# A change to a kernel

A Trainium2 kernel in raw Bass. Each change is traced through the code before it is run; then its result is given, and at the end why.

## The inputs

From the reference program:

~~~python
kernel_name = 'mk_sandwich_d1_jaxref_r4_6f48b5'
~~~

The reference program's inputs, by name, type and shape:

~~~text
L0_attn_x: float32 [4, 1024, 256]
L0_attn_w1: float32 [256, 256]
L0_attn_w2: float32 [256, 256]
L0_attn_w3: float32 [256, 256]
L0_attn_conv_w: float32 [256, 1, 3]
L0_attn_conv_b: float32 [256]
L0_attn_A_w: float32 [512, 256]
L0_attn_A_b: float32 [512]
L0_attn_B_w: float32 [512, 256]
L0_attn_B_b: float32 [512]
L0_attn_C_w: float32 [256, 512]
L0_attn_C_b: float32 [256]
L0_attn_D_w: float32 [256, 256]
L0_attn_D_b: float32 [256]
L0_attn_dl_w: float32 [512, 256]
L0_attn_dl_b: float32 [512]
L0_ffn_ln_gamma: float32 [256]
L0_ffn_ln_beta: float32 [256]
L0_ffn_router_w: float32 [256, 8]
L0_ffn_gate_up_w: float32 [8, 256, 2048]
L0_ffn_down_w: float32 [8, 1024, 256]
L0_ffn_shared_gate_up_w: float32 [256, 512]
L0_ffn_shared_down_w: float32 [256, 256]
~~~

## The kernel

This version passes the check below. Parts that the changes do not touch are left out, as marked.

~~~python
import concourse.bass as bass
from concourse import mybir
from contextlib import ExitStack
F32 = mybir.dt.float32
F32R = mybir.dt.float32r
I32 = mybir.dt.int32
ALU = mybir.AluOpType
ACT = mybir.ActivationFunctionType
AX = mybir.AxisListType
P = 128
B, L, D, H = 4, 1024, 256, 512
E, F, FS, K = 8, 1024, 256, 2
T = B * L
DC, HC, FC, SC = D // P, H // P, F // P, FS // P
HALF = 512
HT = HALF // P
LT = L // P
TT = T // P
# ... lines 19 to 23 left out
DD_AT = C_AT + HC * D
W_COLS = DD_AT + DC * D
W1_AT, W2_AT, W3_AT = 0, DC * D, 2 * DC * D
RT_AT = 3 * DC * D
F_COLS = RT_AT + DC * E
SGU_AT, SDN_AT = 0, DC * 2 * FS
S_COLS = SDN_AT + SC * D
# ... lines 31 to 36 left out
G = 256
GT = G // P
NG = (T * K + E * (G - 1)) // G
CW = 4 * P + D
MAXG = T // G + 1
CAP = T + G
ROW = D + 4
ID, CODE, SECOND, MORE = D, D + 1, D + 2, D + 3
SPARE = E * CAP
WB = E * FC // B
WS = 3
XS = 5
def mixer(nc, x, w_e, w_s, weights, full, consts, shared, xs_dram, x1_dram, acc_dram, fill, w_both, w_full, vec, ident,
          tok_id, pad, zeros, ones, neg_half, tables, group_expert, group_change, group_row, group_code, out):
    with ExitStack() as ctx:
        def sb(name, shape, dt=F32):
            return ctx.enter_context(nc.sbuf_tensor(name, shape, dt))
        def sem(name):
            return ctx.enter_context(nc.semaphore(name))
        w_hi, w_lo = w_both[:, 0:W_COLS], w_both[:, W_COLS:2 * W_COLS]
        x_in = sb("x_in", [P, LT, D])
# ... lines 58 to 72 left out
        xr = sb("xr", [P, HT, D])
        xnt = sb("xnt", [P, XS, DC, HALF])
        w_sh = sb("w_sh", [P, S_COLS])
        n2 = sb("n2", [P, 2, HT, ROW])
# ... lines 77 to 104 left out
        before = sb("before", [P, P])
        slot_round = sb("slot_round", [P, LT, K])
        slot_now = sb("slot_now", [P, 2, HT, K], I32)
        e_raw = sb("e_raw", [P, WS, CW])
        e_high = sb("e_high", [P, WS, CW])
# ... lines 110 to 117 left out
        past = decay[:, 0, 0:(NG + 1) * E].rearrange("p (g e) -> p g e", e=E)
        over = decay[:, 1, 0:E * MAXG].rearrange("p (e j) -> p e j", e=E)
        unused, expert_f, passed_f, row_f, starred = [decay[:, 1, (4 + i) * 48:(4 + i) * 48 + NG + 1] for i in range(5)]
# ... lines 121 to 126 left out
        steps, ends_ready, ends_cleared = sem("plan_steps"), sem("ends_ready"), sem("ends_cleared")
# ... lines 128 to 164 left out
        def free(engine, what):
            if what == "x_ps":
                engine.wait_ge(yn_ready, 2 * B + 1)
            elif what == "gu_ps":
                engine.wait_ge(s_hid, 4 * B)
            elif what == "down_ps":
                engine.wait_ge(s_out, 4 * B)
                engine.wait_ge(slots_ready, B + 2)
            elif what == "xg":
                engine.wait_ge(s_done, 4 * B + 2)
                engine.wait_ge(cv_ready, 2 * B + 2)
            elif what == "gate":
                engine.wait_ge(xs_lo_ready, DC * B)
                engine.wait_ge(plan_ready, 1)
            elif what == "x1":
                engine.wait_ge(x1_stored, 16 + 32 * B)
            elif what == "acc":
                engine.wait_ge(ends_cleared, 16 * (E + 2))
                for i in range(2):
                    for f in range(2):
                        engine.wait_ge(s_stored[i][f], 16 * sum(buf_of(k) == i for k in range(2 * B)))
        flat = lambda v: v.rearrange("p a b -> p (a b)")
        quad = lambda v: v.rearrange("p (a b c) -> p a b c", a=2, b=2)
        ring = [w_both[:, f * 2 * CW:(f + 1) * 2 * CW] for f in range(FC - 2)] + [flat(v[:, :, :])[:, 0:2 * CW] for v in (xs_hi, xs_lo)]
        u_flat, cv_flat, x_flat = flat(u[:, :, :]), flat(cv[:, :, :]), flat(x_in[:, :, :])
        h_flat = [flat(v[:, :, :]) for v in h_hi]
        by_tile = lambda v: v.rearrange("p (t d) -> p t d", d=D)
        acc = [by_tile(flat(xnt[:, k, :, :])) for k in range(XS)] + [by_tile(x_flat[:, k * TC * D:(k + 1) * TC * D]) for k in range(2)]
        acc += [by_tile(flat(s[:, :, :]))]
        homes = (ring, quad(u_flat[:, 0:2 * GT * ROW]), quad(h_flat[0][:, 0:2 * DC * G]), quad(h_flat[0][:, 2 * DC * G:4 * DC * G]),
                 u_flat[:, 2 * GT * ROW:2 * GT * ROW + DC * G].rearrange("p (c g) -> p c g", g=G),
                 cv_flat[:, 0:4 * G].rearrange("p (i g) -> p i g", g=G),
                 h_flat[1][:, 0:4 * G].rearrange("p (i g) -> p i g", g=G), h_flat[1][:, 4 * G:8 * G].rearrange("p (i g) -> p i g", g=G),
                 quad(cv_flat[:, 4 * G:4 * G + 2 * GT * D]), acc, flat(xr[:, :, :]))
        e_sync, e_gpsimd, e_tensor, e_scalar, e_vector = experts(
            nc, ctx, w_s, xs_dram, acc_dram, x1_dram, out, group_expert, group_change, group_row, group_code, vec, ident, neg_half,
            homes, banks, star, free)
        block = ctx.enter_context(nc.Block())
        raw_w = xnt[:, :, :, :].rearrange("p s c l -> p (s c l)")
        y_n = g[:, :, :].rearrange("p c l -> p (c l)").rearrange("p (t d) -> p t d", d=D)
        LINKS = 17 + 2 * K
        UNITS = [(half, j) for half in range(2) for j in range(HC)]
        NU = len(UNITS)
        xt = cv
        counts = banks[5][:, LT * E:(LT + 2) * E]
        hid = [t[:, :, :] for t in (h, delta)]
        sh = [[a_cum[:, :].rearrange("p (t d) -> p t d", d=D), bx[:, :].rearrange("p (t d) -> p t d", d=D)],
              [x_in[:, 0:2, :], x_in[:, 2:4, :]]]
        def round_of(b, half):
            return (b, 0, LT) if b < B - 1 else (b + half, half * HT, HT)
        def hid_of(k):
            return hid[0 if k < B - 1 else k % 2]
        def buf_of(k):
            return 0 if k < B - 1 else k % 2
# ... lines 219 to 222 left out
        ORDER = {
            "sync":
                "n0/0 x0/1 n1/0 x1/1 n2/0 n3/0 n4/0 n5/0 xr0/0 n6/0 n7/0 n8/0 n9/0 n10/0 x0/2 n11/0 n12/0 spare/0 n13/0 n14/0 "
                "x1/2 n15/0 st0/0 n0/1 xr1/0 n1/1 n2/1 sh/0 n3/1 st1/0 n4/1 xr0/1 n5/1 n6/1 n7/1 n8/1 n9/1 n10/1 n11/1 x0/3 n12/1 "
                "n13/1 st0/1 n14/1 n15/1 n0/2 xr1/1 n1/2 n2/2 sh/1 n3/2 n4/2 st1/1 n5/2 x1/3 n6/2 n7/2 n8/2 n9/2 xr0/2 n10/2 "
                "n11/2 n12/2 n13/2 st0/2 n14/2 xr1/2 n15/2 sh/2 n0/3 n1/3 n2/3 n3/3 st1/2 n4/3 n5/3 xr0/3 n6/3 n7/3 n8/3 st0/3 "
                "n9/3 n10/3 xr1/3 n11/3 sh/3 n12/3 rw/3 st1/3 n13/3 sh/4 sh/5 n14/3 n15/3 ww/3 sh/6",
            "tensor":
# ... lines 231 to 242 left out
                "d1.11/3 y1/6 y0/7 y1/7 x0/3 x1/3",
            "scalar":
# ... lines 245 to 265 left out
                "d1.16/3 e0/5 d1.7/3 d1.8/3 w14/3 w15/3 e1/5 s1/6 d1.10/3 e0/6 s0/7 s1/7 e1/6 e0/7 e1/7 x0/3 x1/3",
            "vector":
# ... lines 268 to 285 left out
                "times1/6 clip0/7 d1.11/3 clip1/7 times0/7 times1/7 d1.12/3 x0/3 x1/3",
# ... lines 287 to 302 left out
        def _(sp):
# ... lines 304 to 307 left out
            def passed(semaphore, value):
                sp.wait_ge(semaphore, value)
                sp.sem_inc(sp_seen, 1)
            def rows_of(half):
                return slice(half * HALF, (half + 1) * HALF)
            def load_xr(b, half):
# ... lines 314 to 316 left out
                sp.dma_start(xr[:, :, :], x[b, rows_of(half), :].rearrange("(t p) d -> p t d", p=P)).then_inc(xr_loaded, 16)
            def store_x1(b, half):
                passed(x1_ready, b * 2 + half + 1)
                sp.dma_start(x1_dram[b, rows_of(half), :].rearrange("(t p) d -> p t d", p=P), xr[:, :, :]).then_inc(x1_stored, 16)
            def store_shared(k):
                for f in range(2):
                    rows = slice(k * HALF + f * 2 * P, k * HALF + (f + 1) * 2 * P)
                    sp.wait_ge(s_out, 2 * k + f + 1)
                    sp.dma_start(acc_dram[rows, :].rearrange("(t p) d -> p t d", p=P), sh_of(k)[f]).then_inc(s_stored[buf_of(k)][f], 16)
            def load_raw(c):
                sp.dma_start(e_raw[:, c % WS, :], w_e[c // FC, c % FC, :, :]).then_inc(e_raw_loaded[c % WS], 16)
            def next_chunk(b, n):
# ... lines 329 to 331 left out
                if ahead < B * WB:
# ... lines 333 to 337 left out
                sp.dma_start(to[:, 0:CW], e_high[:, slot, :]).then_inc(e_stored[slot], 16)
                sp.dma_start(to[:, CW:2 * CW], e_raw[:, slot, :]).then_inc(e_stored[slot], 16)
# ... lines 340 to 342 left out
            spare = pad[:, :, :].rearrange("p m d -> p (m d)")
# ... lines 344 to 358 left out
            def spare_rows(b):
                sp.wait_ge(consts_made, 2)
                sp.dma_start(xs_dram[SPARE:SPARE + G, :].rearrange("(p m) d -> p (m d)", p=P), spare).then_inc(ends_cleared, 16)
                sp.wait_ge(start_made, 1)
                sp.dma_start(acc_dram[T:T + G, :].rearrange("(p m) d -> p (m d)", p=P), zeros[:, 0:GT * D]).then_inc(ends_cleared, 16)
# ... lines 364 to 366 left out
            def first_rows(b):
                sp.wait_ge(star_ready, 1)
                sp.wait_ge(cv_ready, 2 * B + 2)
                for half in range(2):
                    sp.wait_ge(scattered[half], (B - 1) * 16 * HT * K)
                rows_of_star(b)
                rows_of_star(b, 1)
            def first_weights(b):
                sp.wait_ge(s_done, 4 * B + 2)
                for i in range(WS):
                    sp.wait_ge(e_stored[i], 32 * ((B * WB - 1 - i) // WS + 1))
                weights_of_star()
            run("sync", {"rw": first_rows, "ww": first_weights, "spare": spare_rows, "x": next_x, "n": lambda b, n: next_chunk(b, n), "xr": load_xr, "st": store_x1,
                         "sh": store_shared})
            sp.wait_ge(ends_ready, 1)
            for e in range(E):
                row = sp.value_load(end_row[0:1, e:e + 1], min_val=e * CAP, max_val=e * CAP + T)
                sp.dma_start(xs_dram[bass.ds(row, G), :].rearrange("(p m) d -> p (m d)", p=P), spare).then_inc(ends_cleared, 16)
            store_shared(2 * B - 1)
            sp.wait_ge(ends_cleared, 16 * (E + 2))
            for half in range(2):
                sp.wait_ge(scattered[half], B * 16 * HT * K)
            sp.wait_ge(plan_ready, 1)
            other_groups()
        @block.tensor
        def _(pe):
            first_turn, all_groups = e_tensor(pe)
            def product(out, hi, lo, x_hi, x_lo, first, last):
                nc.tensor.matmul(out, hi, x_hi, start=first, stop=False)
                nc.tensor.matmul(out, hi, x_lo, start=False, stop=False)
                return nc.tensor.matmul(out, lo, x_hi, start=False, stop=last)
            def full(out, w, x, first, last):
                return nc.tensor.matmul(out, w, x, start=first, stop=last)
            def x_turn(b, n):
# ... lines 401 to 411 left out
            def u_product(b, n):
# ... lines 413 to 417 left out
                for c in range(DC):
                    i = full(banks[n][:, :], W(w_full, W1_AT, c, D, o * P), xt[:, c, cols], c == 0, c == DC - 1)
# ... lines 420 to 450 left out
            def d_stage(b, half, d):
                k = b * 2 + half
                if d in (0, 1):
# ... lines 454 to 462 left out
                    for c in range(DC):
                        product(out, W(w_hi, DD_AT, c, D, o * P), W(w_lo, DD_AT, c, D, o * P),
# ... lines 465 to 467 left out
                    for c in range(HC):
                        i = product(out, W(w_hi, C_AT, c, D, o * P), W(w_lo, C_AT, c, D, o * P),
                                    h_hi[half][:, c, :], h_lo[half][:, c, :], False, c == HC - 1)
                    i.then_inc(s_done, 1)
                if d in (2, 3):
# ... lines 473 to 477 left out
                    for c in range(DC):
                        i = full(banks[6 + o][:, :], W(w_full, W2_AT, c, D, o * P), s[:, c, :], c == 0, c == DC - 1)
                    i.then_inc(g_done, 1)
                if d in (4, 5):
# ... lines 482 to 485 left out
                    for t in ((0, 1), (2, 3))[d - 4]:
                        at = (t % 2) * D
                        out = banks[6 + t // 2][:, at:at + D]
                        toks = slice(t * P, (t + 1) * P)
                        for c in range(DC):
                            full(out, g[:, c, toks], W(w_full, W3_AT, c, D, 0, D), c == 0, False)
# ... lines 492 to 495 left out
                if d in (7, 8):
                    c = d - 7
                    if c == 0:
                        pe.wait_ge(n2_ready, k + 2)
                        pe.wait_ge(slots_ready, b + 1 if b < B - 1 else b + half + 1)
# ... lines 501 to 526 left out
            def sh_gate(k, f):
                if f == 0:
                    pe.wait_ge(w_sh_loaded, 32)
                    pe.wait_ge(u_copied, min(k + 2, B) * 4)
                    pe.wait_ge(bx_ready, min(k + 1, B) * NU + 2)
# ... lines 532 to 539 left out
            def sh_down(k, f):
# ... lines 541 to 543 left out
                for t in range(2):
                    toks = slice((2 * f + t) * P, (2 * f + t + 1) * P)
                    for c in range(SC):
                        i = full(banks[4][:, t * D:(t + 1) * D], hid_of(k)[:, c, toks], W(w_sh, SDN_AT, c, D, 0, D),
# ... lines 548 to 553 left out
        def _(act):
# ... lines 555 to 668 left out
            def w_stage(b, n):
# ... lines 670 to 673 left out
                nc.scalar.activation(e_high[:, (b * WB + n) % WS, :].bitcast(F32R), e_raw[:, (b * WB + n) % WS, :], ACT.Copy).then_inc(e_hi_made, 1)
# ... lines 675 to 678 left out
            def sh_copy(k, f):
# ... lines 680 to 682 left out
                nc.scalar.activation(sh_of(k)[f], banks[4][:, :].rearrange("p (t d) -> p t d", d=D), ACT.Copy).then_inc(s_out, 1)
# ... lines 684 to 688 left out
        def _(dve):
            seeds, first_lo, all_groups = e_vector(dve)
            def moments(source, stats, out, n, order, count, aggregated, all_tiles, var, by, shift, ready):
                for t in range(n):
                    i = nc.vector.bn_stats(stats[:, t, :], source(t))
                i.then_inc(order, 1)
                dve.wait_ge(order, count)
                dve.sem_inc(stats_seen, 1)
                for t in range(n):
                    i = nc.vector.bn_aggr(out[:, t, :], stats[:, t, :])
                i.then_inc(aggregated, 1)
                dve.wait_ge(aggregated, all_tiles)
                nc.vector.tensor_scalar(out[:, :, 0], out[:, :, 0], -1.0, None, ALU.mult)
                nc.vector.tensor_scalar(var, out[:, :, 1], by, shift, ALU.mult, ALU.add).then_inc(ready, 1)
# ... lines 703 to 707 left out
            def bias_sum(b):
# ... lines 709 to 711 left out
                nc.vector.tensor_tensor(cdb[:, :], vec[:, V_CDB:V_CDB + DC], vec[:, V_CDB + DC:V_CDB + 2 * DC],
                                        ALU.add).then_inc(cdb_made, 1)
# ... lines 714 to 718 left out
            def conv_sides(b, o):
                dve.wait_ge(cv0_ready, b * 2 + o + 1)
                nc.vector.scalar_tensor_tensor(out=cv[:, o, :], in0=u[:, o, 0:L],
                                               scalar=vec[:, V_CW + 3 * o:V_CW + 3 * o + 1],
                                               in1=cv[:, o, :], op0=ALU.mult, op1=ALU.add).then_inc(a_order, 1)
                dve.wait_ge(a_order, b * DC + o + 1)
                nc.vector.scalar_tensor_tensor(out=cv[:, o, :], in0=u[:, o, 2:L + 2],
                                               scalar=vec[:, V_CW + 3 * o + 2:V_CW + 3 * o + 3],
                                               in1=cv[:, o, :], op0=ALU.mult, op1=ALU.add).then_inc(cv_ready, 1)
# ... lines 728 to 730 left out
            def delta_unit(b, n):
                half, j = UNITS[n]
                dve.wait_ge(ln_ready, b * NU + n + 1)
                nc.vector.scalar_tensor_tensor(out=delta[:, n % 2, :], in0=banks[n % 2][:, :],
                                               scalar=vec[:, V_DLB + j:V_DLB + j + 1], in1=delta[:, n % 2, :],
                                               op0=ALU.add, op1=ALU.max).then_inc(delta_ready, 1)
            def da_unit(b, n):
# ... lines 738 to 742 left out
                nc.vector.scalar_tensor_tensor(out=decay[:, n % 2, :], in0=banks[2 + n % 2][:, :],
                                               scalar=vec[:, V_AB + j:V_AB + j + 1], in1=delta[:, n % 2, :],
                                               op0=ALU.add, op1=ALU.mult).then_inc(da_ready, 1)
            def acum_unit(b, n):
# ... lines 747 to 754 left out
                nc.vector.tensor_tensor_scan(a_cum[:, :], decay[:, n % 2, :], zeros[:, 0:HALF],
                                             1.0 if first else carry_a[:, j:j + 1], ALU.mult, ALU.add).then_inc(acum_ready, 1)
# ... lines 757 to 759 left out
            def bx_unit(b, n):
# ... lines 761 to 767 left out
                nc.vector.scalar_tensor_tensor(out=bx[:, :], in0=banks[4][:, :],
                                               scalar=vec[:, V_BB + j:V_BB + j + 1], in1=a_cum[:, :],
                                               op0=ALU.add, op1=ALU.mult).then_inc(bx_ready, 1)
            def h_unit(b, n):
# ... lines 772 to 779 left out
                nc.vector.tensor_tensor_scan(h[:, n % 2, :], ones[:, 0:HALF], bx[:, :],
                                             0.0 if first else carry_h[:, j:j + 1], ALU.mult, ALU.add).then_inc(h_ready, 1)
# ... lines 782 to 784 left out
            def d_stage(b, half, d):
# ... lines 786 to 794 left out
                if d == 6:
                    dve.wait_ge(yn_ready, k + 2)
                    dve.wait_ge(xr_loaded, k * 16 + 16)
                    nc.vector.tensor_tensor(xr[:, :, :], xr[:, :, :], y_n[:, :, :], ALU.add).then_inc(x1_ready, 1)
# ... lines 799 to 803 left out
                rows = n2[:, :, :, :].rearrange("p h t c -> p (h t) c")[:, first:first + n, :]
# ... lines 805 to 817 left out
                if d == 11:
# ... lines 819 to 835 left out
                    nc.vector.tensor_reduce(count[:, :], both[:, :, :], AX.X, ALU.add).then_inc(counted, 1)
# ... lines 837 to 844 left out
                    nc.vector.tensor_tensor(rows[:, :, MORE:MORE + 1].rearrange("p t k -> p (t k)"), bests,
                                            totals, ALU.mult)
                    nc.vector.tensor_copy(rows[:, :, ID:ID + 1].rearrange("p t k -> p (t k)").bitcast(I32),
                                          tok_id[:, b * LT + first:b * LT + first + n])
                if d == 12:
                    dve.wait_ge(counts_done, r + 1)
                    link(nc.vector.tensor_tensor(offset[:, :], fill[:, :], counts[:, 0:E], ALU.add), 13)
                    nc.vector.tensor_tensor(fill[:, :], fill[:, :], counts[:, E:2 * E], ALU.add)
                    link(nc.vector.tensor_tensor(offset[:, :], offset[:, :], count[:, :], ALU.add), 14)
                    link(nc.vector.tensor_tensor(offset[:, :], offset[:, :], run_sum[:, :, n - 1], ALU.subtract), 15)
                    link(nc.vector.tensor_tensor(run_sum[:, :, :], run_sum[:, :, :],
                                                 offset[:, :].unsqueeze(2).to_broadcast([P, E, n]), ALU.add), 16)
                    for m in range(K):
                        link(nc.vector.tensor_tensor(scores, picks[m],
                                                     run_sum[:, :, :].rearrange("p e t -> p t e"), ALU.mult), 17 + 2 * m)
                        link(nc.vector.tensor_reduce(slot_round[:, 0:n, m:m + 1], scores, AX.X, ALU.add), 18 + 2 * m)
# ... lines 861 to 872 left out
            dve.sem_inc(slots_ready, 1)
            dve.sem_inc(yn_ready, 1)
            dve.sem_inc(route_steps, 1)
            dve.sem_inc(delta_ready, 2)
            dve.sem_inc(da_ready, 2)
            dve.sem_inc(bx_ready, 2)
            dve.sem_inc(cv_ready, 2)
            dve.sem_inc(n2_ready, 1)
            seeds()
            def w_stage(b, n):
                dve.wait_ge(e_hi_made, b * WB + n + 1)
                nc.vector.tensor_tensor(e_raw[:, (b * WB + n) % WS, :], e_raw[:, (b * WB + n) % WS, :], e_high[:, (b * WB + n) % WS, :],
                                        ALU.subtract).then_inc(e_lo_made, 1)
            def sh_clip(k, f):
                dve.wait_ge(sg_done, 2 * k + f + 1)
                if buf_of(k) == 0:
                    dve.wait_ge(h_lo_ready, min(k + 1, B) * NU + 2)
                else:
                    dve.wait_ge(da_ready, B * NU + 2)
                if k >= 1:
                    dve.wait_ge(sd_done, 2 * k if k < B else 2 * k - 2)
# ... lines 894 to 900 left out
            def fullest(b):
# ... lines 902 to 910 left out
                chosen(nc.vector.tensor_scalar(star_f[:, :], star_code[:, :], -1.0, float(E), ALU.mult, ALU.add), 7)
                nc.vector.tensor_copy(star[:, 0:1], star_f[:, :])
                for par in range(2):
                    i = nc.vector.tensor_scalar(star[:, 1 + par:2 + par], star_f[:, :], float(CAP), float(par * G), ALU.mult, ALU.add)
# ... lines 915 to 924 left out
            nc.vector.tensor_scalar(end_row[:, :], fill[:, :], 1.0, None, ALU.add).then_inc(ends_ready, 1)
# ... lines 926 to 928 left out
            planned(nc.vector.tensor_reduce(groups[:, :], over[:, :, :], AX.X, ALU.add))
            planned(nc.vector.tensor_tensor(n_all[:, :], groups[:, :], star_mask[:, :], ALU.mult))
            planned(nc.vector.tensor_reduce(star_groups[:, :], n_all[:, :], AX.X, ALU.add))
            planned(nc.vector.tensor_tensor(groups[:, :], groups[:, :], n_all[:, :], ALU.subtract))
            planned(nc.vector.tensor_scalar(starred[:, :], number[:, :], star_groups[:, 0:1], None, ALU.is_lt))
            planned(nc.vector.tensor_tensor_scan(group_end[:, :], ones[:, 0:E], groups[:, :], 0.0, ALU.mult, ALU.add))
            planned(nc.vector.tensor_scalar(group_end[:, :], group_end[:, :], star_groups[:, 0:1], None, ALU.add))
            planned(nc.vector.tensor_tensor(past[:, :, :], group_no[:, :, :],
                                         group_end[:, :].unsqueeze(1).to_broadcast([P, NG + 1, E]), ALU.is_ge))
            planned(nc.vector.tensor_reduce(expert_f[:, :], past[:, :, 0:E - 1], AX.X, ALU.add))
            planned(nc.vector.scalar_tensor_tensor(out=expert_f[:, :], in0=starred[:, :], scalar=star_f[:, 0:1], in1=expert_f[:, :],
                                                op0=ALU.mult, op1=ALU.add))
            nc.vector.tensor_copy(group_expert[:, :], expert_f[:, :])
            nc.vector.tensor_scalar(group_code[:, :], expert_f[:, :], -1.0, float(E), ALU.mult, ALU.add)
            nc.vector.memset(group_change[:, 0:1], 1)
            nc.vector.tensor_tensor(group_change[:, 1:NG + 1], expert_f[:, 1:NG + 1], expert_f[:, 0:NG], ALU.not_equal)
            planned(nc.vector.tensor_tensor(group_no[:, :, 0:E - 1], past[:, :, 0:E - 1],
                                         groups[:, 0:E - 1].unsqueeze(1).to_broadcast([P, NG + 1, E - 1]), ALU.mult))
            planned(nc.vector.tensor_reduce(passed_f[:, :], group_no[:, :, 0:E - 1], AX.X, ALU.add))
            planned(nc.vector.tensor_tensor(row_f[:, :], number[:, :], passed_f[:, :], ALU.subtract))
            planned(nc.vector.scalar_tensor_tensor(out=row_f[:, :], in0=starred[:, :], scalar=star_groups[:, 0:1], in1=row_f[:, :],
                                                op0=ALU.mult, op1=ALU.add))
            planned(nc.vector.tensor_scalar(row_f[:, :], row_f[:, :], star_groups[:, 0:1], None, ALU.subtract))
            planned(nc.vector.scalar_tensor_tensor(out=unused[:, :], in0=row_f[:, :], scalar=float(-(CAP // G)), in1=past[:, :, E - 1],
                                                op0=ALU.add, op1=ALU.mult))
            planned(nc.vector.tensor_tensor(row_f[:, :], row_f[:, :], unused[:, :], ALU.subtract))
            planned(nc.vector.tensor_scalar(row_f[:, :], row_f[:, :], float(G), None, ALU.mult))
            planned(nc.vector.scalar_tensor_tensor(out=row_f[:, :], in0=expert_f[:, :], scalar=float(CAP), in1=row_f[:, :],
                                                op0=ALU.mult, op1=ALU.add))
# ... lines 958 to 960 left out
        def _(pool):
            all_groups = e_gpsimd(pool)
            def root(rs, var, nm, minus_mean, order, count, ready):
                nc.gpsimd.tensor_tensor(rs, var, neg_half[:, 0:rs.shape[1]], ALU.pow).then_inc(order, 1)
                pool.wait_ge(order, count)
                nc.gpsimd.tensor_tensor(nm, minus_mean, rs, ALU.mult).then_inc(ready, 1)
            def make_tables(b):
                nc.gpsimd.iota(tok_id[:, :], pattern=[[P, TT]], base=0, channel_multiplier=1)
                nc.gpsimd.memset(pad[:, :, :], 0.0).then_inc(pad_set, 1)
# ... lines 970 to 972 left out
                for j in range(MAXG):
                    nc.gpsimd.memset(limits[:, :, j:j + 1], float(j * G - 1))
                for j in range(NG + 1):
                    nc.gpsimd.memset(group_no[:, j:j + 1, :], float(j))
                    nc.gpsimd.memset(number[:, j:j + 1], float(j))
                nc.gpsimd.iota(pad[:, :, ID:ID + 1].bitcast(I32), pattern=[[1, GT]], base=T, channel_multiplier=GT).then_inc(consts_made, 1)
# ... lines 979 to 987 left out
            def d_stage(b, half, d):
# ... lines 989 to 995 left out
                if d >= 12:
                    t = d - 12
                    if t == 0:
                        pool.wait_ge(slots_ready, round_of(b, half)[0] + 2)
                        pool.sem_inc(pool_seen, 1)
                    for m in range(K):
                        nc.gpsimd.indirect_dma_start(
                            out=xs_dram, out_offset=bass.IndirectOffsetOnAxis(ap=slot_now[:, half, t, m:m + 1], axis=0),
# ... lines 1004 to 1011 left out
            pool.sem_inc(h_lo_ready, 2)
            pool.sem_inc(s_done, 2)
            pool.sem_inc(w3_done, 4)
            pool.sem_inc(x1_stored, 16)
            pool.wait_ge(start_made, 1)
            run("gpsimd", {"m": x_root, "tab": make_tables, "lo": h_remainder, "d": d_stage})
            all_groups()
TC = 4
NC = TT // TC
def token_rows(dram):
    return dram.rearrange("b l d -> (b l) d").rearrange("(c t p) d -> c p t d", t=TC, p=P)
def experts(nc, ctx, w_s, xs_dram, acc_dram, x1_dram, out, group_expert, group_change, group_row, group_code, vec, ident, neg_half,
            homes, banks, star, free):
    def sb(name, shape, dt=F32):
        return ctx.enter_context(nc.sbuf_tensor(name, shape, dt))
    def sem(name):
        return ctx.enter_context(nc.semaphore(name))
    LAG = 3
    w, rows, xg_hi, xg_lo, xg_f, gate, hg_hi, hg_lo, y, acc, small = homes
    e_hi, e_lo = [chunk[:, 0:CW] for chunk in w], [chunk[:, CW:2 * CW] for chunk in w]
    ids = sb("ids", [P, 2, GT], I32)
    part = sb("part", [P, GT])
    share = sb("share", [P, 2, GT])
    meta_steps, meta_ready, seen = sem("meta_steps"), sem("meta_ready"), sem("y_seen")
    cells = NC * TC
    st = small[:, 0:6 * cells].rearrange("p (c t k) -> p c t k", c=NC, k=6)
    mv = small[:, 6 * cells:8 * cells].rearrange("p (c t k) -> p c t k", c=NC, k=2)
    ve, rs, nm = [small[:, (8 + i) * cells:(9 + i) * cells].rearrange("p (c t) -> p c t", c=NC) for i in range(3)]
    acc_loaded = [sem(f"f_loaded{c}") for c in range(NC)]
    order, moments_seen, aggregated, moments = sem("f_order"), sem("f_seen"), sem("f_aggregated"), sem("f_moments")
    rooted, rs_ready, normed = sem("f_rooted"), sem("f_rs_ready"), sem("f_normed")
    x1_copied, out_added, all_added = sem("x1_copied"), sem("out_added"), sem("all_added")
    gu_ps, down_ps, x_ps = banks[0:2], [banks[2:4], banks[4:6]], banks[6]
    loaded = [sem(f"chunk_loaded{f}") for f in range(FC)]
    rows_loaded = [sem(f"x_rows_loaded{i}") for i in range(2)]
    x_turned, x_hi_ready, x_f_ready, x_lo_ready = sem("x_turned"), sem("x_hi_ready"), sem("x_f_ready"), sem("x_lo_ready")
    gu_done, down_done = sem("e_gu_done"), sem("e_down_done")
    clipped, silu_ready, h_ready = sem("e_clipped"), sem("e_silu"), sem("e_h_ready")
    h_hi_ready, h_lo_ready, y_ready = sem("e_h_hi"), sem("e_h_lo"), sem("e_y_ready")
    y_added = [sem(f"y_added{i}") for i in range(2)]
    def groups(eng, turn):
        turn(0, 0)
        with eng.Fori(0, (NG - 1) // 2) as i:
            for k in range(2):
                turn(i * 2 + 1 + k, 1 - k)
    assert NG % 2 == 1
    def sync(sp):
        def load_rows(g, par):
            row = sp.value_load(group_row[0:1, bass.ds(g, 1)], min_val=0, max_val=SPARE)
            sp.dma_start(rows[:, par, :, :], xs_dram[bass.ds(row, G), :].rearrange("(t p) d -> p t d", p=P)
# ... lines 1062 to 1065 left out
        def turn(g, par):
            e = sp.value_load(group_expert[0:1, bass.ds(g, 1)], min_val=0, max_val=E - 1)
            new = sp.value_load(group_change[0:1, bass.ds(g, 1)], min_val=0, max_val=1)
            for f in range(FC):
                load_chunk(g, f, e, new)
                if f == 1:
                    if not (isinstance(g, int) and g == 0):
                        sp.wait_ge(x_turned, g * DC + DC)
                        sp.wait_ge(meta_ready, g)
                    load_rows(g + 1, 1 - par)
        def first_rows(b, par=0):
            row = sp.value_load(star[0:1, 1 + par:2 + par], min_val=0, max_val=SPARE)
            sp.dma_start(rows[:, par, :, :], xs_dram[bass.ds(row, G), :].rearrange("(t p) d -> p t d", p=P)
                         ).then_inc(rows_loaded[par], 16)
        def first_weights():
            e = sp.value_load(star[0:1, 0:1], min_val=0, max_val=E - 1)
            for f in range(FC):
                sp.dma_start(w[f].bitcast(F32), w_s[e, f, :, :]).then_inc(loaded[f], 16)
        def others():
            turn(1, 1)
            turn(2, 0)
            free(sp, "x1")
            for b in range(B):
                sp.dma_start(out[b, :, :], x1_dram[b, :, :]).then_inc(x1_copied, 16)
            with sp.Fori(0, (NG - 3) // 2) as i:
                for k in range(2):
                    turn(i * 2 + 3 + k, 1 - k)
            for par in range(2):
                sp.wait_ge(rows_loaded[par], 16 * (NG // 2 + 1))
            sp.wait_ge(all_added, 1)
            for c in range(NC):
                sp.dma_start(acc[c], acc_dram[c * TC * P:(c + 1) * TC * P, :].rearrange("(t p) d -> p t d", p=P)
                             ).then_inc(acc_loaded[c], 16)
            sp.wait_ge(out_added, 16 * NC)
        return first_rows, first_weights, others
    def gpsimd(pool):
        def add_y(g, par):
            pool.wait_ge(y_ready, g + 3)
            if not (isinstance(g, int) and g == 0):
                pool.wait_ge(y_added[1 - par], (g_half(g, par) + par) * 16 * GT)
            pool.sem_inc(seen, 1)
            for t in range(GT):
                nc.gpsimd.indirect_dma_start(
                    out=acc_dram, out_offset=bass.IndirectOffsetOnAxis(ap=ids[:, par, t:t + 1], axis=0),
                    in_=y[:, par, t, :], in_offset=None, compute_op=ALU.add).then_inc(y_added[par], 16)
        def rest():
            free(pool, "acc")
            groups(pool, add_y)
            pool.wait_ge(y_added[0], 16 * GT * ((NG + 1) // 2))
            pool.wait_ge(y_added[1], 16 * GT * (NG // 2))
            pool.sem_inc(all_added, 1)
            def root(c):
                pool.wait_ge(moments, c + 1)
                nc.gpsimd.tensor_tensor(rs[:, c, :], ve[:, c, :], neg_half[:, 0:TC], ALU.pow).then_inc(rooted, 1)
                pool.wait_ge(rooted, c + 1)
                nc.gpsimd.tensor_tensor(nm[:, c, :], mv[:, c, :, 0], rs[:, c, :], ALU.mult).then_inc(rs_ready, 1)
            def add_out(c):
                if c == 0:
                    pool.wait_ge(x1_copied, 16 * B)
                pool.wait_ge(normed, c + 1)
                nc.gpsimd.dma_start(token_rows(out)[c, :, :, :], acc[c], accum_op=ALU.add).then_inc(out_added, 16)
            root(0)
            for c in range(1, NC):
                root(c)
                add_out(c - 1)
            add_out(NC - 1)
        return rest
    def tensor(pe):
        def turn_rows(g, par, c):
            if c == 0:
                pe.wait_ge(rows_loaded[par], (g_half(g, par)) * 16 + 16)
                if isinstance(g, int) and g == 0:
                    free(pe, "x_ps")
            pe.wait_ge(x_f_ready, g * DC + c + 1)
            for t in range(GT):
                i = nc.tensor.transpose(x_ps[:, t * P:(t + 1) * P], rows[:, par, t, c * P:(c + 1) * P], ident[:, :])
            i.then_inc(x_turned, 1)
        def gate_up(g, par, f):
            pe.wait_ge(loaded[f], g * 16 + 16)
            if f == 0:
                pe.wait_ge(x_lo_ready, g * DC + DC)
            pe.wait_ge(h_ready, g * FC + f + 1)
            for m, at in enumerate((0, 2 * P)):
                out = gu_ps[f % 2][:, m * G:(m + 1) * G]
                for c in range(DC):
                    cols = slice(at + c * P, at + (c + 1) * P)
                    nc.tensor.matmul(out, e_hi[f][:, cols], xg_hi[:, par, c, :], start=c == 0, stop=False)
                    nc.tensor.matmul(out, e_hi[f][:, cols], xg_lo[:, par, c, :], start=False, stop=False)
                    i = nc.tensor.matmul(out, e_lo[f][:, cols], xg_hi[:, par, c, :], start=False, stop=c == DC - 1)
            i.then_inc(gu_done, 1)
        def down(g, par, f):
# ... lines 1157 to 1159 left out
            for t in range(GT):
                toks = slice(t * P, (t + 1) * P)
                out = down_ps[par][t][:, 0:D]
                nc.tensor.matmul(out, hg_hi[:, f % 4, toks], e_hi[f][:, 4 * P:CW], start=f == 0, stop=False)
                nc.tensor.matmul(out, hg_hi[:, f % 4, toks], e_lo[f][:, 4 * P:CW], start=False, stop=False)
                i = nc.tensor.matmul(out, hg_lo[:, f % 4, toks], e_hi[f][:, 4 * P:CW], start=False, stop=f == FC - 1)
            i.then_inc(down_done, 1)
        def turn(g, par):
            for f in range(FC):
                gate_up(g, par, f)
                if f >= LAG:
                    down(g, par, f - LAG)
                elif not (isinstance(g, int) and g == 0):
                    down(g - 1, 1 - par, FC + f - LAG)
                if f in (1, 4):
                    turn_rows(g + 1, 1 - par, (f - 1) // 3)
        def first_turn(b, c):
            turn_rows(0, 0, c)
        def rest():
            free(pe, "gu_ps")
            turn(0, 0)
            free(pe, "down_ps")
            with pe.Fori(0, (NG - 1) // 2) as i:
                for k in range(2):
                    turn(i * 2 + 1 + k, 1 - k)
            for f in range(FC - LAG, FC):
                down(NG - 1, (NG - 1) % 2, f)
        return first_turn, rest
    def scalar(act):
        def rows_hi(g, par, c):
            act.wait_ge(x_turned, g * DC + c + 1)
            nc.scalar.activation(xg_hi[:, par, c, :], x_ps[:, 0:G], ACT.Identity,
                                 bias=vec[:, V_BE + c:V_BE + c + 1],
                                 scale=vec[:, V_G + c:V_G + c + 1]).then_inc(x_hi_ready, 1)
            nc.scalar.activation(xg_f[:, c, :], x_ps[:, 0:G], ACT.Identity,
                                 bias=vec[:, V_BE + c:V_BE + c + 1],
                                 scale=vec[:, V_G + c:V_G + c + 1]).then_inc(x_f_ready, 1)
        def h_high(g, f):
            act.wait_ge(h_ready, g * FC + f + 1 + 2)
            nc.scalar.activation(hg_hi[:, f % 4, :], gate[:, f % 4, :], ACT.Copy).then_inc(h_hi_ready, 1)
        def turn(g, par):
            for f in range(FC):
                if f >= 1:
                    h_high(g, f - 1)
                elif not (isinstance(g, int) and g == 0):
                    h_high(g - 1, FC - 1)
                act.wait_ge(clipped, g * FC + f + 1)
                nc.scalar.activation(gate[:, f % 4, :], gate[:, f % 4, :], ACT.Silu).then_inc(silu_ready, 1)
                if f in (2, 5):
                    rows_hi(g + 1, 1 - par, (f - 2) // 3)
        def first_hi(b, c):
            if c == 0:
                free(act, "xg")
            rows_hi(0, 0, c)
        def rest():
            act.sem_inc(down_done, FC)
            groups(act, turn)
            h_high(NG - 1, FC - 1)
            for c in range(NC):
                act.wait_ge(rs_ready, c + 1)
                for t in range(TC):
                    i = nc.scalar.activation(acc[c][:, t, :], acc[c][:, t, :], ACT.Identity, bias=nm[:, c, t:t + 1],
                                             scale=rs[:, c, t:t + 1])
                i.then_inc(normed, 1)
        return first_hi, rest
    def vector(dve):
        def rows_lo(g, par, c):
            dve.wait_ge(x_f_ready, g * DC + c + 2)
            nc.vector.tensor_tensor(xg_lo[:, par, c, :], xg_f[:, c, :], xg_hi[:, par, c, :],
                                    ALU.subtract).then_inc(x_lo_ready, 1)
        def copy_y(g, par):
            dve.wait_ge(down_done, (g + 1) * FC + FC)
            for t in range(GT):
                i = nc.vector.tensor_scalar(y[:, par, t, :], down_ps[par][t][:, 0:D], share[:, par, t:t + 1], None, ALU.mult)
            i.then_inc(y_ready, 1)
        def weigh(g, par):
            meta = lambda at: rows[:, par, :, at:at + 1].rearrange("p t k -> p (t k)")
            dve.wait_ge(rows_loaded[par], g_half(g, par) * 16 + 16)
            if not (isinstance(g, int) and g < 2):
                dve.wait_ge(y_added[par], g_half(g, par) * 16 * GT)
            nc.vector.scalar_tensor_tensor(out=part[:, :], in0=meta(CODE), scalar=group_code[:, bass.ds(g, 1)],
                                           in1=meta(MORE), op0=ALU.is_equal, op1=ALU.mult).then_inc(meta_steps, 1)
            nc.vector.tensor_copy(ids[:, par, :], meta(ID).bitcast(I32))
            dve.wait_ge(meta_steps, g + 1)
            nc.vector.tensor_tensor(share[:, par, :], part[:, :], meta(SECOND), ALU.add).then_inc(meta_ready, 1)
        def h_low(g, f):
            dve.wait_ge(h_hi_ready, g * FC + f + 1)
            nc.vector.tensor_tensor(hg_lo[:, f % 4, :], gate[:, f % 4, :], hg_hi[:, f % 4, :],
                                    ALU.subtract).then_inc(h_lo_ready, 1)
        def turn(g, par):
            for f in range(FC):
                dve.wait_ge(gu_done, g * FC + f + 1)
                nc.vector.tensor_scalar(gate[:, f % 4, :], gu_ps[f % 2][:, 0:G], CLIP, -CLIP,
                                        ALU.min, ALU.max).then_inc(clipped, 1)
                if f >= 1:
                    h_low(g, f - 1)
                elif not (isinstance(g, int) and g == 0):
                    h_low(g - 1, FC - 1)
                dve.wait_ge(silu_ready, g * FC + f + 1)
                nc.vector.tensor_tensor(gate[:, f % 4, :], gu_ps[f % 2][:, G:2 * G], gate[:, f % 4, :],
                                        ALU.mult).then_inc(h_ready, 1)
                if f == 2:
                    weigh(g, par)
                if f == LAG and not (isinstance(g, int) and g == 0):
                    copy_y(g - 1, 1 - par)
                if f in (3, 6):
                    rows_lo(g + 1, 1 - par, (f - 3) // 3)
        def seeds():
            dve.sem_inc(x_f_ready, 1)
            dve.sem_inc(h_ready, 2)
            dve.sem_inc(y_ready, 2)
        def first_lo(b, c):
            rows_lo(0, 0, c)
        def rest():
            free(dve, "gate")
            groups(dve, turn)
            h_low(NG - 1, FC - 1)
            copy_y(NG - 1, 0)
            for c in range(NC):
                dve.wait_ge(acc_loaded[c], 16)
                for t in range(TC):
                    i = nc.vector.bn_stats(st[:, c, t, :], acc[c][:, t, :])
                i.then_inc(order, 1)
                dve.wait_ge(order, c + 1)
                dve.sem_inc(moments_seen, 1)
                for t in range(TC):
                    i = nc.vector.bn_aggr(mv[:, c, t, :], st[:, c, t, :])
                i.then_inc(aggregated, 1)
                dve.wait_ge(aggregated, c + 1)
                nc.vector.tensor_scalar(mv[:, c, :, 0], mv[:, c, :, 0], -1.0, None, ALU.mult)
                nc.vector.tensor_scalar(ve[:, c, :], mv[:, c, :, 1], 1.0, EPS, ALU.mult, ALU.add).then_inc(moments, 1)
        return seeds, first_lo, rest
    return sync, gpsimd, tensor, scalar, vector
def g_half(g, par):
    if isinstance(g, int):
        return g // 2
    return (g - par) // 2
def program(nc, d, out):
    scratch = lambda name, shape: nc.dram_tensor(name, shape, F32, kind="Internal").ap()
    x1_dram = scratch("x1_scratch", (B, L, D))
    xs_dram = scratch("xs_scratch", (SPARE + G, ROW))
    acc_dram = scratch("acc_scratch", (T + G, D))
    w_s = scratch("w_split", (E, FC, P, 2 * CW))
    with ExitStack() as ctx:
        def sb(name, shape, dt=F32):
            return ctx.enter_context(nc.sbuf_tensor(name, shape, dt))
        vec = sb("vec", [P, V_COLS])
        group_expert = sb("group_expert", [P, NG + 1], I32)
        group_change = sb("group_change", [P, NG + 1], I32)
        group_row = sb("group_row", [P, NG + 1], I32)
        group_code = sb("group_code", [P, NG + 1])
        zeros = sb("zeros", [P, GT * D])
        tok_id = sb("tok_id", [P, TT], I32)
        pad = sb("pad", [P, GT, ROW])
        tables = [sb("start_row", [P, E]), sb("limits", [P, E, MAXG]), sb("group_no", [P, NG + 1, E]), sb("number", [P, NG + 1])]
# ... lines 1315 to 1317 left out
        with ExitStack() as first:
            def sb1(name, shape, dt=F32):
                return first.enter_context(nc.sbuf_tensor(name, shape, dt))
# ... lines 1321 to 1323 left out
            mixer(nc, d["x"], d["w_e"], w_s,
# ... lines 1325 to 1327 left out
                  d["vecs"], [(SGU_AT, d["sgu"], DC), (SDN_AT, d["sdn"], SC)], xs_dram, x1_dram, acc_dram,
                  fill, w_both, w_full, vec, ident, tok_id, pad, zeros, ones, neg_half, tables,
                  group_expert, group_change, group_row, group_code, out)
def kernel(**inputs):
# ... lines 1332 to 1341 left out
    arrays["w_e"] = np.concatenate([gu, a["f_down_w"].reshape(E, FC, P, D)], axis=3)
# ... lines 1343 to 1347 left out
    out = nc.dram_tensor("out", (B, L, D), F32, kind="ExternalOutput").ap()
    program(nc, d, out)
    return run(nc, [arrays], core_ids=[0]).results[0]["out"]
~~~

## The check

Each version is built for the chip and then run in the instruction-level simulator with its race detector on. The run must end, and the outputs must be finite and agree with the reference within bounds. A version can fail by a data race, a semaphore race, a deadlock, NaN or inf, wrong values, a read of memory that it has not written, or a refusal by the build. The simulator fills memory that was never written with NaN and refuses most reads of bytes that still belong to an earlier tile. The race detector takes semaphore waits and drains, with what follows from them, as order. Queue order serves between TensorE's matmuls and transposes, except in the row-tile case below; on another engine it does not order a compute instruction's write after an earlier compute instruction's read, whatever the distance. It also counts as data races, when nothing orders them, two engines on one PSUM bank and 32-partition quadrant, reads included; two matmuls from different row tiles of one tiling mode into one bank and quadrant; and two Pool instructions in which different Q7 cores both read or both write the same 16 partitions, the cores being counted from each operand's start partition. A wait on an engine's compute instruction covers its earlier compute instructions. Most reads of SBUF or PSUM bytes last written under another tensor's name are refused, padding included.

## Change 1, to the kernel above

~~~diff
--- before.py
+++ after.py
@@ -381,7 +381,7 @@
             sp.wait_ge(ends_ready, 1)
             for e in range(E):
                 row = sp.value_load(end_row[0:1, e:e + 1], min_val=e * CAP, max_val=e * CAP + T)
-                sp.dma_start(xs_dram[bass.ds(row, G), :].rearrange("(p m) d -> p (m d)", p=P), spare).then_inc(ends_cleared, 16)
+                sp.dma_start(xs_dram[bass.ds(row, G), D:ROW].rearrange("(p m) d -> p m d", p=P), pad[:, :, D:ROW]).then_inc(ends_cleared, 16)
             store_shared(2 * B - 1)
             sp.wait_ge(ends_cleared, 16 * (E + 2))
             for half in range(2):
~~~

### Trace

1. There is one hunk, in the sync engine's tail loop over `E`. The destination narrows from `xs_dram[bass.ds(row, G), :]` (256 rows of 260 floats) to columns `D:ROW` (256 to 259). The source changes from the flat view `spare` to `pad[:, :, D:ROW]`. The increment of 16 on `ends_cleared` stays. No other buffer, semaphore or wait is touched.

2. Sizes: `T` = 4096, `G` = 256, `GT` = 2, `CAP` = 4352, `ROW` = 260, `SPARE` = 8 * 4352 = 34816, `NG` = (8192 + 2040) // 256 = 39. `xs_dram` is an Internal scratch of (35072, 260) and `pad` is [128, 2, 260].

3. Are the operands legal? The destination view `(p m) d -> p m d` gives 128 x 2 x 4, and the source gives 128 x 2 x 4. Both are float32 with the partition in the leading dim and a contiguous last dim of 4. That is 256 runs of 16 bytes, far under the Trainium skill's limit of 65,535 descriptors per engine for DMAs from SP. Short runs cost speed only. Shape and engine close cleanly.

4. Does the semaphore arithmetic hold? `spare_rows` contributes 2 * 16 and the loop 8 * 16, so 160. The waits `sp.wait_ge(ends_cleared, 16 * (E + 2))` and the same one in `free(..., "acc")` ask for 160. The count is unchanged, so no hang arises here.

5. Is `pad` ready under its own name? `make_tables` writes it with `nc.gpsimd.memset(pad[:, :, :], 0.0)` and an iota into column `ID`, ending in `consts_made`. `spare_rows` waits `consts_made` >= 2 earlier on the same sync stream. The new source bytes are a subset of the old ones, hence written.

6. Could the narrower write race with the scatter? The indirect scatters place tokens in slots below the end row, and this loop starts at `end_row = fill + 1`. The destination is a subset of the earlier region, and the waits have not moved. No new overlap appears.

7. Who now writes columns 0 to 255 of the padding rows? The printed writers of `xs_dram` are the token scatter (`indirect_dma_start(out=xs_dram, ...)`), the `SPARE` rows in `spare_rows`, and this loop. The scatter fills only occupied slots. `spare_rows` covers rows 34816 to 35071 only. After the change nothing printed writes the first 256 floats of rows `row` to `row + 255`. Before the change `spare` carried zeros there.

8. Are those columns read? `load_rows` copies `xs_dram[bass.ds(row, G), :]`, whole rows including columns 0 to 255, into `rows[:, par]`. Groups are rounded up: `MAXG` limits at `j * G - 1` give each expert one group per started 256 rows. Take an expert with 1000 tokens: four groups, 1024 rows, and the last group reads 24 rows past the end. The first turn reads the fullest expert's opening rows through `first_rows`, likely full ones; a middle turn reaches an expert's last group and its tail. The tails vanish only if all eight counts are multiples of 256, which routed data will not give.

9. Does zero metadata excuse it? `CODE`, `SECOND` and `MORE` are zero and `ID` is `T` or higher, so `share` is 0 and `add_y` targets `acc_dram` rows 4096 to 4351, which the final loads never fetch. That shields the result only from finite junk. The row DMA itself reads the unwritten bytes, which the simulator fills with NaN. Next come `nc.tensor.transpose(x_ps..., rows[:, par, t, ...], ident)`, then `rows_hi`, the gate and up products, and in `copy_y` NaN times 0, which is still NaN. The masking comes after the read and cannot undo it.

10. Could an earlier write have covered these bytes? Slots grow monotonically through `fill`, so rows past the final end were never occupied. Lines 1062 to 1065 are left out, but the printed destination rows are already whole-row reads. The suspicion stands.

11. Weighing: operand shape, semaphores and ordering close. The certain fault is that the data columns of the padding rows are never written, while `load_rows` fetches them for any expert whose count is not a multiple of 256. The expected first failure is that read of unwritten scratch, with NaN in the group's compute as its other face.

Verdict before the run: it reads memory that it has not written, or goes out of bounds (chance of passing: 5 in 100).

### Result

The version produced NaN or inf.

~~~text
NonfiniteError: xs_scratch has 52480 nan elements, 78.84615384615384%
~~~

## Why change 1 failed

Another version passed the same check. Against the failing version (the hunks that bear on the fault; 6 others are left out):

~~~diff
--- before.py
+++ after.py
@@ -381,7 +382,7 @@
             sp.wait_ge(ends_ready, 1)
             for e in range(E):
                 row = sp.value_load(end_row[0:1, e:e + 1], min_val=e * CAP, max_val=e * CAP + T)
-                sp.dma_start(xs_dram[bass.ds(row, G), D:ROW].rearrange("(p m) d -> p m d", p=P), pad[:, :, D:ROW]).then_inc(ends_cleared, 16)
+                sp.dma_start(xs_dram[bass.ds(row, G), :].rearrange("(p m) d -> p (m d)", p=P), spare).then_inc(ends_cleared, 16)
             store_shared(2 * B - 1)
             sp.wait_ge(ends_cleared, 16 * (E + 2))
             for half in range(2):
~~~

The deciding rule comes from the check and its message: scratch that was never written holds NaN, and the run stops when such values turn up. The changed loop writes `xs_dram[bass.ds(row, G), D:ROW]` from `pad[:, :, D:ROW]`, which is four of 260 columns. No printed line now writes columns 0 to 255 of the rows after an expert's last token. `load_rows` and `first_rows` still fetch whole rows of `xs_dram[bass.ds(row, G), :]`.

The arithmetic fits one such window. 256 * 260 = 66560 elements, and 52480 / 66560 = 78.846%. 52480 = 205 * 256, so 51 rows held tokens and 205 were padding whose four metadata columns were finite. The message names the scratch but not the instruction; a row load in the expert phase is the likely reader.

The hunk shown restores `spare`, the flat view of the whole of `pad`, whose data columns are zero. That cures the fault. The six other hunks are left out above as not bearing on the fault.

On a chip the old scratch bytes would be read instead. Padding shares are zero and their ids are 4096 or more, rows that the final loads skip, so finite junk would not reach `out`. Whether a NaN would spread to other tokens in `nc.tensor.transpose` is settled by no page, so harm is unclear (not run).

The trace in hindsight. Steps 7 and 8 decided it: columns 0 to 255 lose their only printed writer while whole rows are still read. The sizes recount correctly: `NG` = 10232 // 256 = 39, `SPARE` = 34816, increments 160, and 1000 tokens leave 24 padding rows. Step 9 is overstated in "shields the result only from finite junk": zero shares times NaN would also land in rows 4096 to 4351, which the final loads never fetch, so the "only" holds just if the transpose spreads NaN, which the printed lines do not show. The result settles step 10's doubt: those rows had no earlier write. Its remark on left-out lines bore no weight. The verdict's words "or goes out of bounds" name a second fault that no step argues and that the message does not report.

To carry over. When a fill of padding rows in scratch is narrowed to some columns, check every later load of those rows: if it still takes whole rows, each dropped column needs another writer, even where zero weights discard the result.
